# A change to a kernel

A Trainium2 kernel in Tile for eight cores. Each change is traced through the code before it is run; then its result is given, and at the end why.

## The inputs

From the reference program:

~~~python
kernel_name = 'mk_metaformer_d1_conv_nhwc256_r2_977fab'
~~~

The reference program's inputs, by name, type and shape, before any split over the cores:

~~~text
x: bfloat16 [4, 32, 32, 128]
L0_conv_w_offset: bfloat16 [3, 3, 128, 27]
L0_conv_b_offset: bfloat16 [27]
L0_conv_filt: bfloat16 [128, 128, 3, 3]
L0_ffn_gate_w: bfloat16 [128, 8]
L0_ffn_gate_b: bfloat16 [8]
L0_ffn_W1: bfloat16 [8, 128, 256]
L0_ffn_b1: bfloat16 [8, 256]
L0_ffn_W2: bfloat16 [8, 256, 128]
L0_ffn_b2: bfloat16 [8, 128]
~~~

## The kernel

This version passes the check below.

~~~python
import numpy as np
import concourse.bass as bass
from concourse import mybir
F32 = mybir.dt.float32
BF16 = mybir.dt.bfloat16
F16 = mybir.dt.float16
ALU = mybir.AluOpType
ACT = mybir.ActivationFunctionType
CORES = 8
TILES = 4
CHUNKS = 6
E = 8
def input_shard_spec():
    return {"x": (("core_a", "core_b"), None, None, None)}
def kernel(tc, ins, outs):
    nc = tc.nc
    out = outs[0]
    x = ins["x"].rearrange("b h w c -> (b h w) c")
    p = np.arange(128)
    a, w = p // 32, p % 32
    base = np.zeros((128, 27), np.float32)
    base[:, 0:9] = (a + 2)[:, None]
    base[:, 9:18] = w[:, None] + (np.arange(9) % 3)[None, :] - 1
    tie = np.tile(-1e-6 * np.arange(8, dtype=np.float32), (128, 1))
    const_np = np.concatenate(
        [
            np.eye(128, dtype=np.float32),
            base,
            np.tile(np.arange(32, dtype=np.float32), (128, 1)),
            tie,
            a[:, None],
            a[:, None] + 4,
            np.ones((128, 1)),
        ],
        axis=1,
    ).astype(np.float32)
    const_dram = nc.inline_tensor(np.ascontiguousarray(const_np), name="const_tab")
    flags_np = np.full((2, CHUNKS + 1), 1e-6, np.float32)
    flags_np[1, CHUNKS] = 16
    flags_np[0, CHUNKS] = 0
    flags_np[0, 0] = 3e38
    flags_np[1, CHUNKS - 1] = 3e38
    flags_dram = nc.inline_tensor(flags_np, name="flag_tab")
    zeros_dram = nc.inline_tensor(np.zeros((1, 1024), np.float32), name="zero_tab")
    with (
        tc.sbuf_pool(name="cst", bufs=1) as cst,
        tc.sbuf_pool(name="wk", bufs=2) as wk,
        tc.sbuf_pool(name="big", bufs=1) as big,
        tc.psum_pool(name="pA", bufs=1) as pA,
        tc.psum_pool(name="pB", bufs=4) as pB,
        tc.psum_pool(name="pO", bufs=1) as pO,
        tc.psum_pool(name="pC", bufs=2) as pC,
    ):
        nc.scalar.preload_act_table(ACT.Gelu)
        pid = nc.sync.partition_id()
        half = pid % 2
        xl = big.tile([128, CHUNKS, 128], BF16, name="xl")
        flags = cst.tile([128, CHUNKS + 1], F32, name="flags")
        cf = cst.tile([128, 198], F32, name="cf")
        woff = cst.tile([128, 9, 27], BF16, name="woff")
        boff = cst.tile([128, 27], BF16, name="boff")
        filt = cst.tile([128, 1152], BF16, name="filt")
        gw = cst.tile([128, 8], BF16, name="gw")
        gbb = cst.tile([128, 8], BF16, name="gbb")
        gwb = cst.tile([128, 8], BF16, name="gwb")
        w1b = cst.tile([128, 8, 256], BF16, name="w1b")
        b2p = cst.tile([128, 128], BF16, name="b2p")
        w1 = cst.tile([128, 8, 256], BF16, name="w1")
        w2 = cst.tile([128, 8, 2, 128], BF16, name="w2")
        warm = cst.tile([128, 512], BF16, name="warm")
        nc.vector.memset(warm[:], 0.5)
        for i in range(16):
            pw = pB.tile([128, 512], F32, name="pw", tag="B")
            nc.tensor.matmul(pw[:], lhsT=warm[:, 0:128], rhs=warm[:], start=True, stop=True)
        nc.scalar.dma_start(out=cf[:], in_=const_dram[:, :])
        nc.sync.dma_start(
            out=xl[:, 1:5, :], in_=x[bass.ds(half * 512, 512), :].rearrange("(j p) c -> p j c", p=128)
        )
        nc.sync.dma_start(
            out=xl[:, 0:6:5, :],
            in_=x[bass.ds(half * 384, 640), :].rearrange("(g p) c -> p g c", p=128)[:, 0:5:4, :],
        )
        nc.sync.dma_start(out=flags[:], in_=flags_dram[bass.ds(half, 1), :].broadcast_to([128, CHUNKS + 1]))
        nc.scalar.dma_start(out=woff[:], in_=ins["L0_conv_w_offset"].rearrange("i j c o -> c (i j) o"))
        nc.scalar.dma_start(
            out=boff[:], in_=ins["L0_conv_b_offset"].rearrange("(a o) -> a o", a=1).broadcast_to([128, 27])
        )
        nc.sync.dma_start(out=filt[:], in_=ins["L0_conv_filt"].rearrange("f c i j -> f (c i j)"))
        nc.sync.dma_start(out=w1[1:128], in_=ins["L0_ffn_W1"][:, 1:128, :].rearrange("e d h -> d e h"))
        nc.sync.dma_start(
            out=w1b[1:128],
            in_=ins["L0_ffn_W1"][:, 0:1, :].rearrange("e a h -> a e h").broadcast_to([127, 8, 256]),
        )
        nc.sync.dma_start(out=w1[0:1], in_=ins["L0_ffn_b1"].rearrange("(a e) h -> a e h", a=1))
        nc.sync.dma_start(
            out=w1b[0:1].rearrange("a e h -> a (e h)"), in_=zeros_dram[:, :].bitcast(BF16)
        )
        nc.sync.dma_start(out=gw[:], in_=ins["L0_ffn_gate_w"][:, :])
        nc.sync.dma_start(out=gwb[:], in_=ins["L0_ffn_gate_w"][0:1, :].broadcast_to([128, 8]))
        nc.sync.dma_start(
            out=gbb[:], in_=ins["L0_ffn_gate_b"].rearrange("(a o) -> a o", a=1).broadcast_to([128, 8])
        )
        nc.gpsimd.memset(b2p[:], 0.0)
        nc.sync.dma_start(out=b2p[0:8, :], in_=ins["L0_ffn_b2"][:, :])
        nc.sync.dma_start(out=w2[:], in_=ins["L0_ffn_W2"].rearrange("e (k h) d -> h e k d", k=2))
        ident = cst.tile([128, 128], F16, name="ident")
        identb = cst.tile([128, 128], BF16, name="identb")
        basec = cst.tile([128, 27], F32, name="basec")
        mhalf = cst.tile([128, 8], F32, name="mhalf")
        iota = cf[:, 155:187]
        lo_y, hi_y, ones = cf[:, 195:196], cf[:, 196:197], cf[:, 197:198]
        xT = [big.tile([128, CHUNKS, 4, 32], F16, name=f"xT{i}") for i in range(3)]
        xTr = [v[:].rearrange("c j r w -> c (j r) w") for v in xT]
        Z = [[big.tile([128, 3, 128], F16, name=f"Z{ki}_{j}") for j in range(5)] for ki in range(3)]
        filtT = cst.tile([128, 9, 128], F16, name="filtT")
        offA = big.tile([128, TILES, 27], F32, name="offA")
        off = [offA[:, t] for t in range(TILES)]
        mkA = big.tile([128, TILES, 9], F32, name="mkA")
        okA = big.tile([128, TILES, 9], F32, name="okA")
        tres = [big.tile([128, 2, 128], F32, name=f"tres{q}") for q in range(2)]
        res = big.tile([128, TILES, 128], F32, name="res")
        xn2T = [big.tile([128, 2, 128], F16, name=f"xn2T{q}") for q in range(2)]
        xn2s = [big.tile([128, 128], F16, name=f"xn2_{t}") for t in range(TILES)]
        cwp = [big.tile([128, 2, 128], F16, name=f"cwp{q}") for q in range(2)]
        cws = [big.tile([128, 2, 8], F32, name=f"cw{q}") for q in range(2)]
        w1c = cst.tile([128, 8, 256], F16, name="w1c")
        gwc = cst.tile([128, 8], F16, name="gwc")
        gbt = cst.tile([128, 8], F32, name="gbt")
        nc.gpsimd.memset(mhalf[:], -0.5)
        nc.gpsimd.memset(xTr[0][:, :, 0:1], 0.0)
        nc.gpsimd.memset(xTr[2][:, :, 31:32], 0.0)
        nc.gpsimd.tensor_copy(identb[:], cf[:, 0:128])
        GROUPS = [slice(1, 3), slice(3, 5), slice(0, 6, 5)]
        mv = [big.tile([128, 2, 2], F32, name=f"mv{g}") for g in range(3)]
        rs = [big.tile([128, 2], F32, name=f"rs{g}") for g in range(3)]
        nm = [big.tile([128, 2], F32, name=f"nm{g}") for g in range(3)]
        xn = [big.tile([128, 2, 128], F16, name=f"xn{g}") for g in range(3)]
        pxs, sts = [None] * 3, [None] * 3
        def ln_stats(g):
            xg = xl[:, GROUPS[g], :]
            st = wk.tile([128, 2, 6], F32, name="st")
            for i in range(2):
                nc.vector.bn_stats(st[:, i, :], xg[:, i, :])
            sts[g] = st
        def ln_rstd(g):
            for i in range(2):
                nc.vector.bn_aggr(mv[g][:, i, :], sts[g][:, i, :])
            if g < 2:
                nc.vector.tensor_scalar_add(rs[g][:], mv[g][:, :, 1], 1e-6)
            else:
                nc.vector.tensor_tensor(rs[g][:], mv[g][:, :, 1], flags[:, 0:6:5], ALU.add)
            nc.gpsimd.tensor_tensor(rs[g][:], rs[g][:], mhalf[:, 0:2], ALU.pow)
        def ln_norm(g, eng):
            xg = xl[:, GROUPS[g], :]
            nc.vector.scalar_tensor_tensor(nm[g][:], mv[g][:, :, 0], -1.0, rs[g][:], ALU.mult, ALU.mult)
            px = pB.tile([128, 2, 4, 32], F16, name="px", tag="B")
            for i in range(2):
                sc, bi = rs[g][:, i : i + 1], nm[g][:, i : i + 1]
                if eng is nc.scalar and i == 1:
                    nc.scalar.activation(xn[g][:, i, :], xg[:, i, :], ACT.Identity, bias=bi, scale=sc)
                else:
                    nc.vector.tensor_scalar(xn[g][:, i, :], xg[:, i, :], sc, bi, ALU.mult, ALU.add)
            for i in range(2):
                nc.tensor.transpose(px[:, i].rearrange("c r w -> c (r w)"), xn[g][:, i, :], ident[:])
            pxs[g] = px
        def ln_copy(g, copy):
            px, sl = pxs[g], GROUPS[g]
            copy(xT[0][:, sl, :, 1:32], px[:, :, :, 0:31])
            copy(xT[1][:, sl], px[:])
            copy(xT[2][:, sl, :, 0:31], px[:, :, :, 1:32])
        def filt_transposes():
            fv = filt[:].rearrange("f (c k) -> f k c", k=9)
            for g in range(3):
                pt = pB.tile([128, 3, 128], BF16, name="pt", tag="B")
                for k in range(3):
                    nc.tensor.transpose(pt[:, k, :], fv[:, 3 * g + k, :], identb[:])
                nc.scalar.copy(filtT[:, 3 * g : 3 * g + 3, :], pt[:])
        def make_off(t):
            po = pC.tile([128, 27], F32, name="po", tag="C")
            for k in range(9):
                ki, kj = divmod(k, 3)
                r = 4 * t + 3 + ki
                nc.tensor.matmul(
                    po[:],
                    lhsT=xTr[kj][:, r : r + 4, :].rearrange("c r w -> c (r w)"),
                    rhs=woff[:, k, :],
                    start=(k == 0),
                    stop=(k == 8),
                )
            nc.vector.tensor_add(off[t], po[:], basec[:])
            nc.scalar.activation(mkA[:, t], off[t][:, 18:27], ACT.Tanh, scale=0.5)
        def near_mask(t):
            nc.vector.tensor_scalar(okA[:, t], off[t][:, 0:9], lo_y, None, ALU.is_ge)
            nc.vector.scalar_tensor_tensor(okA[:, t], off[t][:, 0:9], hi_y, okA[:, t], ALU.is_le, ALU.mult)
        def make_z(j, ki):
            pz = pB.tile([128, 3, 128], F32, name="pz", tag="B")
            r = 4 * j + 1 + ki
            nc.tensor.matmul(
                pz[:],
                lhsT=xTr[1][:, r : r + 4, :].rearrange("c r w -> c (r w)"),
                rhs=filtT[:, 3 * ki : 3 * ki + 3, :],
                start=True,
                stop=True,
            )
            nc.scalar.copy(Z[ki][j][:], pz[:])
        SEQ = [1, 0, 2, 3]
        SLOT = {t: i % 2 for i, t in enumerate(SEQ)}
        dds = [big.tile([128, 9, 40], F32, name=f"dd{i}") for i in range(2)]
        mks = [big.tile([128, 9], F32, name=f"mk{i}") for i in range(2)]
        hhs = [big.tile([128, 9, 40], F16, name=f"hh{i}") for i in range(2)]
        hys = [big.tile([128, 9, 8, 2], F16, name=f"hy{i}") for i in range(2)]
        def hat_dist(t, eng, ks=slice(0, 9)):
            dd, n = dds[SLOT[t]][:, ks], ks.stop - ks.start
            eng.tensor_tensor(
                dd[:, :, 0:32],
                off[t][:, 9:18][:, ks].unsqueeze(2).to_broadcast([128, n, 32]),
                iota.unsqueeze(1).to_broadcast([128, n, 32]),
                ALU.subtract,
            )
            eng.tensor_tensor(
                dd[:, :, 32:40],
                off[t][:, 0:9][:, ks].unsqueeze(2).to_broadcast([128, n, 8]),
                iota[:, 0:8].unsqueeze(1).to_broadcast([128, n, 8]),
                ALU.subtract,
            )
            nc.scalar.activation(dd, dd, ACT.Abs)
        def hat_mask(t):
            nc.gpsimd.tensor_scalar(mkA[:, t], mkA[:, t], 0.5, 0.5, ALU.mult, ALU.add)
            nc.gpsimd.tensor_tensor(mks[SLOT[t]][:], mkA[:, t], okA[:, t], ALU.mult)
        def hat_weights(t, ks=slice(0, 9)):
            hh, hy, n = hhs[SLOT[t]][:, ks], hys[SLOT[t]][:, ks], ks.stop - ks.start
            nc.vector.tensor_scalar(hh, dds[SLOT[t]][:, ks], 1.0, -1.0, ALU.min, ALU.add)
            nc.vector.tensor_tensor(
                hy,
                hh[:, :, 32:40].unsqueeze(3).to_broadcast([128, n, 8, 2]),
                mks[SLOT[t]][:, ks].unsqueeze(2).unsqueeze(3).to_broadcast([128, n, 8, 2]),
                ALU.mult,
            )
        STEPS = [(t, ki) for t in SEQ for ki in range(3)]
        STs, pss, Ss, pcs = {}, {}, {}, {}
        def products(t, ki):
            hh, hy = hhs[SLOT[t]], hys[SLOT[t]]
            ST = wk.tile([128, 3, 8, 16, 2], F16, name="ST", bufs=4)
            for kj in (2, 0, 1):
                k = 3 * ki + kj
                eng = nc.gpsimd if kj == 2 and ki < 2 and (t, ki) != STEPS[0] else nc.vector
                eng.tensor_tensor(
                    ST[:, kj],
                    hy[:, k].unsqueeze(2).to_broadcast([128, 8, 16, 2]),
                    hh[:, k, 0:32].rearrange("p (a b) -> p a b", b=2).unsqueeze(1).to_broadcast([128, 8, 16, 2]),
                    ALU.mult,
                )
            STs[t, ki] = ST
        def transposes(t, ki):
            ps = pB.tile([128, 3, 2, 128], F16, name="ps", tag="B")
            for kj in range(3):
                for ch in range(2):
                    nc.tensor.transpose(
                        ps[:, kj, ch, :],
                        STs[t, ki][:, kj, 4 * ch : 4 * ch + 4].rearrange("p a b c -> p (a b c)"),
                        ident[:],
                    )
            s = wk.tile([128, 3, 2, 128], F16, name="S", bufs=4)
            if ki < 2:
                nc.scalar.copy(s[:], ps[:])
            else:
                nc.vector.tensor_copy(s[:], ps[:])
            Ss[t, ki] = s
        def gather(t, ki):
            if ki == 0:
                pcs[t] = pO.tile([128, 128], F32, name="pc", tag="O")
            for kj in range(3):
                for ch in range(2):
                    nc.tensor.matmul(
                        pcs[t][:],
                        lhsT=Ss[t, ki][:, kj, ch, :],
                        rhs=Z[ki][t + ch][:, kj, :],
                        start=(ki == 0 and kj == 0 and ch == 0),
                        stop=(ki == 2 and kj == 2 and ch == 1),
                    )
        ln2 = {}
        def residual(t):
            q, i = divmod(t, 2)
            nc.vector.tensor_add(tres[q][:, i, :], pcs[t][:], res[:, t, :])
        def ln2_stats(t):
            q, i = divmod(t, 2)
            tr = tres[q][:, i, :]
            st2 = wk.tile([128, 6], F32, name="st2")
            mv2 = wk.tile([128, 2], F32, name="mv2")
            nc.vector.bn_stats(st2[:], tr)
            nc.vector.bn_aggr(mv2[:], st2[:])
            rs2 = wk.tile([128, 1], F32, name="rs2")
            nc.vector.tensor_scalar_add(rs2[:], mv2[:, 1:2], 1e-5)
            nc.gpsimd.tensor_tensor(rs2[:], rs2[:], mhalf[:, 0:1], ALU.pow)
            ln2[t] = (mv2, rs2)
        def ln2_norm(t):
            q, i = divmod(t, 2)
            mv2, rs2 = ln2[t]
            nm2 = wk.tile([128, 1], F32, name="nm2")
            nc.vector.scalar_tensor_tensor(nm2[:], mv2[:, 0:1], -1.0, rs2[:], ALU.mult, ALU.mult)
            nc.vector.tensor_scalar(
                xn2s[t][:, 1:128], tres[q][:, i, 1:128], rs2[:], nm2[:], ALU.mult, ALU.add
            )
        def ln2_transpose(t):
            q, i = divmod(t, 2)
            pt2 = pA.tile([128, 128], F16, name="pt2", tag="A")
            nc.tensor.transpose(pt2[:], xn2s[t][:], ident[:])
            nc.scalar.copy(xn2T[q][:, i, :], pt2[:])
        lgs = [big.tile([128, 2, 8], F32, name=f"lg{q}") for q in range(2)]
        m8s = [big.tile([128, 2, 8], F32, name=f"m8{q}") for q in range(2)]
        ths = [big.tile([128, 2, 8], F32, name=f"th{q}") for q in range(2)]
        def gate_a(q):
            pg = pA.tile([128, 2, 8], F32, name="pg", tag="A")
            for i in range(2):
                nc.tensor.matmul(pg[:, i, :], lhsT=xn2T[q][:, i, :], rhs=gwc[:], start=True, stop=True)
            lg, m8, th = lgs[q], m8s[q], ths[q]
            nc.vector.tensor_tensor(lg[:], pg[:], gbt[:].unsqueeze(1).to_broadcast([128, 2, 8]), ALU.add)
            for i in range(2):
                nc.vector.max(m8[:, i, :], lg[:, i, :])
            z = wk.tile([128, 2, 8], F32, name="z")
            nc.vector.tensor_tensor(z[:], lg[:], m8[:, :, 0:1].to_broadcast([128, 2, 8]), ALU.subtract)
            nc.scalar.activation(th[:], z[:], ACT.Tanh, scale=0.5)
        def gate_b(q):
            lg, m8, th = lgs[q], m8s[q], ths[q]
            den = wk.tile([128, 2, 8], F32, name="den")
            nc.vector.tensor_scalar(den[:], th[:], -1.0, 1.0, ALU.mult, ALU.add)
            nc.vector.reciprocal(den[:], den[:])
            ex = wk.tile([128, 2, 8], F32, name="ex")
            nc.vector.scalar_tensor_tensor(ex[:], th[:], 1.0, den[:], ALU.add, ALU.mult)
            sm = wk.tile([128, 2], F32, name="sm")
            nc.vector.reduce_sum(sm[:], ex[:], axis=mybir.AxisListType.X)
            nc.vector.reciprocal(sm[:], sm[:])
            sel = wk.tile([128, 2, 8], F32, name="sel")
            for i in range(2):
                nc.vector.tensor_scalar(
                    sel[:, i, :], lg[:, i, :], m8[:, i, 1:2], sm[:, i : i + 1], ALU.is_ge, ALU.mult
                )
            nc.vector.tensor_mul(cws[q][:], sel[:], ex[:])
            nc.gpsimd.tensor_copy(cwp[q][:, :, 0:8], cws[q][:])
        paccs, cwTs = {}, {}
        def expert_bias(q):
            pct = pA.tile([128, 2, 128], F16, name="pct", tag="A")
            for i in range(2):
                nc.tensor.transpose(pct[:, i, :], cwp[q][:, i, :], ident[:])
            cwTs[q] = wk.tile([128, 2, 128], F16, name="cwT")
            nc.vector.tensor_copy(cwTs[q][:], pct[:])
        hs, mines = {}, {}
        def ffn_up(t, g):
            ph = pB.tile([128, 2, 2, 128], F32, name="ph", tag="B")
            for j in range(2):
                for kc in range(2):
                    nc.tensor.matmul(
                        ph[:, j, kc, :],
                        lhsT=w1c[:, 2 * g + j, 128 * kc : 128 * kc + 128],
                        rhs=xn2T[t // 2][:, t % 2, :],
                        start=True,
                        stop=True,
                    )
            h = wk.tile([128, 2, 2, 128], BF16, name="h", bufs=8)
            nc.scalar.activation(h[:], ph[:], ACT.Gelu)
            hs[t, g] = h
        def ffn_down(t, gs):
            q, i = divmod(t, 2)
            n = 2 * len(gs)
            py = pB.tile([128, n, 128], F32, name="py", tag="B")
            for j in range(n):
                h = hs[t, gs[j // 2]]
                for kc in range(2):
                    nc.tensor.matmul(
                        py[:, j, :],
                        lhsT=h[:, j % 2, kc, :],
                        rhs=w2[:, 2 * gs[0] + j, kc, :],
                        start=(kc == 0),
                        stop=(kc == 1),
                    )
            return py
        def ffn_sum(t, gs, last):
            q, i = divmod(t, 2)
            n = 2 * len(gs)
            py = ffn_down(t, gs)
            ys = wk.tile([128, n, 128], F16, name="ys", bufs=3)
            nc.vector.tensor_tensor(
                ys[:], py[:], cws[q][:, i, 2 * gs[0] : 2 * gs[0] + n].unsqueeze(2).to_broadcast([128, n, 128]), ALU.mult
            )
            for j in range(n):
                nc.tensor.matmul(
                    paccs[t][:], lhsT=ident[:], rhs=ys[:, j, :], start=False, stop=(last and j == n - 1)
                )
        ov = out.rearrange("b h w c -> (b h w) c").rearrange("(r t p) c -> p t r c", r=8, t=TILES, p=128)
        def far_samples():
            bad = big.tile([128, TILES, 9], F32, name="bad")
            nc.vector.tensor_mul(bad[:], mkA[:], okA[:])
            nc.vector.tensor_sub(bad[:], mkA[:], bad[:])
            ya = big.tile([128, TILES, 9], F32, name="ya")
            for t in range(TILES):
                for ki in range(3):
                    nc.vector.tensor_scalar(
                        ya[:, t, 3 * ki : 3 * ki + 3],
                        off[t][:, 3 * ki : 3 * ki + 3],
                        flags[:, CHUNKS : CHUNKS + 1],
                        float(ki - 3 + 4 * t),
                        ALU.add,
                        ALU.add,
                    )
            hxa = big.tile([128, TILES, 9, 32], F16, name="hxa")
            for t in range(TILES):
                dx = wk.tile([128, 9, 32], F32, name="dx")
                nc.vector.tensor_tensor(
                    dx[:],
                    off[t][:, 9:18].unsqueeze(2).to_broadcast([128, 9, 32]),
                    iota.unsqueeze(1).to_broadcast([128, 9, 32]),
                    ALU.subtract,
                )
                nc.scalar.activation(dx[:], dx[:], ACT.Abs)
                nc.vector.tensor_scalar(hxa[:, t], dx[:], 1.0, -1.0, ALU.min, ALU.add)
            with tc.For_i(0, 8) as c:
                xc = wk.tile([128, 128], BF16, name="xc")
                nc.sync.dma_start(out=xc[:], in_=x[bass.ds(c * 128, 128), :])
                stc = wk.tile([128, 6], F32, name="stc")
                mvc = wk.tile([128, 2], F32, name="mvc")
                nc.vector.bn_stats(stc[:], xc[:])
                nc.vector.bn_aggr(mvc[:], stc[:])
                rsc = wk.tile([128, 1], F32, name="rsc")
                nc.vector.tensor_scalar_add(rsc[:], mvc[:, 1:2], 1e-6)
                nc.gpsimd.tensor_tensor(rsc[:], rsc[:], mhalf[:, 0:1], ALU.pow)
                nmc = wk.tile([128, 1], F32, name="nmc")
                nc.vector.scalar_tensor_tensor(nmc[:], mvc[:, 0:1], -1.0, rsc[:], ALU.mult, ALU.mult)
                xnc = wk.tile([128, 128], F16, name="xnc")
                nc.vector.tensor_scalar(xnc[:], xc[:], rsc[:], nmc[:], ALU.mult, ALU.add)
                pxc = pA.tile([128, 128], F16, name="pxc", tag="A")
                nc.tensor.transpose(pxc[:], xnc[:], ident[:])
                xcT = wk.tile([128, 128], F16, name="xcT")
                nc.vector.tensor_copy(xcT[:], pxc[:])
                zc = wk.tile([128, 9, 128], F16, name="zc")
                for ki in range(3):
                    pz = pB.tile([128, 3, 128], F32, name="pzc", tag="B")
                    nc.tensor.matmul(
                        pz[:], lhsT=xcT[:], rhs=filtT[:, 3 * ki : 3 * ki + 3, :], start=True, stop=True
                    )
                    nc.scalar.copy(zc[:, 3 * ki : 3 * ki + 3, :], pz[:])
                for t in range(TILES):
                    dy = wk.tile([128, 9, 4], F32, name="dy")
                    nc.vector.tensor_tensor(
                        dy[:],
                        ya[:, t].unsqueeze(2).to_broadcast([128, 9, 4]),
                        iota[:, 0:4].unsqueeze(1).to_broadcast([128, 9, 4]),
                        ALU.subtract,
                    )
                    nc.scalar.activation(dy[:], dy[:], ACT.Abs)
                    nc.vector.tensor_scalar(dy[:], dy[:], 1.0, -1.0, ALU.min, ALU.add)
                    hyc = wk.tile([128, 9, 4], F16, name="hyc")
                    nc.vector.tensor_tensor(
                        hyc[:], dy[:], bad[:, t].unsqueeze(2).to_broadcast([128, 9, 4]), ALU.mult
                    )
                    pf = pC.tile([128, 128], F32, name="pf", tag="C")
                    for ki in range(3):
                        SF = wk.tile([128, 3, 4, 32], F16, name="SF")
                        for kj in range(3):
                            k = 3 * ki + kj
                            nc.vector.tensor_tensor(
                                SF[:, kj],
                                hyc[:, k].unsqueeze(2).to_broadcast([128, 4, 32]),
                                hxa[:, t, k].unsqueeze(1).to_broadcast([128, 4, 32]),
                                ALU.mult,
                            )
                        psf = pB.tile([128, 3, 128], F16, name="psf", tag="B")
                        for kj in range(3):
                            nc.tensor.transpose(
                                psf[:, kj, :], SF[:, kj].rearrange("p a b -> p (a b)"), ident[:]
                            )
                        sf = wk.tile([128, 3, 128], F16, name="sf")
                        nc.scalar.copy(sf[:], psf[:])
                        for kj in range(3):
                            k = 3 * ki + kj
                            nc.tensor.matmul(
                                pf[:], lhsT=sf[:, kj, :], rhs=zc[:, k, :], start=(k == 0), stop=(k == 8)
                            )
                    nc.vector.tensor_add(res[:, t, :], res[:, t, :], pf[:])
                nc.vector.tensor_scalar_add(ya[:], ya[:], -4.0)
        ENG = mybir.EngineType
        with tc.manual_schedule(engines={ENG.DVE, ENG.Activation, ENG.Pool, ENG.PE}):
            ln_stats(0)
            ln_rstd(0)
            ln_stats(1)
            nc.vector.tensor_copy(ident[:], cf[:, 0:128])
            ln_rstd(1)
            nc.gpsimd.tensor_tensor(basec[:], cf[:, 128:155], boff[:], ALU.add)
            ln_norm(0, nc.scalar)
            ln_copy(0, nc.scalar.copy)
            ln_stats(2)
            filt_transposes()
            ln_norm(1, nc.vector)
            ln_rstd(2)
            ln_copy(1, nc.vector.tensor_copy)
            nc.gpsimd.tensor_copy(res[:], xl[:, 1:5, :])
            make_off(1)
            hat_dist(1, nc.vector, slice(0, 3))
            hat_dist(1, nc.vector, slice(3, 9))
            near_mask(1)
            hat_mask(1)
            make_z(1, 0)
            make_z(2, 0)
            hat_weights(1, slice(0, 3))
            products(1, 0)
            hat_weights(1, slice(3, 9))
        def ffn_consts():
            tc.keep_in_program_order(nc.gpsimd.tensor_tensor(gbt[:], cf[:, 187:195], gbb[:], ALU.add))
            tc.keep_in_program_order(nc.gpsimd.tensor_tensor(gwc[:], gw[:], gwb[:], ALU.subtract))
            for t in range(TILES):
                nc.gpsimd.memset(xn2s[t][:, 0:1], 1.0)
            for q in range(2):
                nc.gpsimd.memset(cwp[q][:], 0.0)
        def make_w1c(e, eng):
            tc.keep_in_program_order(
                eng.tensor_tensor(w1c[:, e, :], w1[:, e, :], w1b[:, e, :], ALU.subtract)
            )
        cnt = cst.tile([128, 1], F32, name="cnt")
        near = cst.tile([1, 1], mybir.dt.int32, name="near")
        def count_near():
            nc.vector.reduce_sum(cnt[:], okA[:].rearrange("p t k -> p (t k)"), axis=mybir.AxisListType.X)
            pn = pA.tile([1, 1], F32, name="pn", tag="A")
            nc.tensor.matmul(pn[:], lhsT=cnt[:], rhs=ones, start=True, stop=True)
            nc.vector.tensor_copy(near[:], pn[:])
        def step(g):
            t, ki = STEPS[g]
            idx = g // 3
            nxt = SEQ[idx + 1] if idx < 3 else None
            prv = SEQ[idx - 1] if idx else None
            if g + 1 < len(STEPS):
                products(*STEPS[g + 1])
            transposes(t, ki)
            if g:
                gather(*STEPS[g - 1])
            for zj, zk in {
                0: [(1, 1), (2, 1)],
                1: [(1, 2), (2, 2), (0, 0)],
                2: [(0, 1), (0, 2)],
            }.get(g, [({1: 3, 2: 4}[idx], ki)] if idx in (1, 2) else []):
                if g == 1 and zj == 0:
                    make_off(0)
                    near_mask(0)
                    hat_dist(0, nc.gpsimd)
                    hat_mask(0)
                make_z(zj, zk)
            if g == 0:
                ln_norm(2, nc.vector)
                ln_copy(2, nc.scalar.copy)
            elif g == 1:
                make_off(2)
                make_off(3)
                hat_weights(0)
            elif g == 2:
                near_mask(2)
                near_mask(3)
                count_near()
            elif nxt is not None and ki == 0:
                hat_dist(nxt, nc.gpsimd)
                hat_mask(nxt)
            elif nxt is not None and ki == 1:
                hat_weights(nxt)
            if prv is not None:
                if ki == 1:
                    residual(prv)
                    ln2_stats(prv)
                if ki == 2:
                    ln2_norm(prv)
                    ln2_transpose(prv)
            if g == 4:
                ffn_consts()
            if 1 <= g <= 8:
                make_w1c(g - 1, nc.vector)
        def ffn_begin(t, gs):
            for g in gs:
                ffn_up(t, g)
        def ffn_first(t):
            paccs[t] = pC.tile([128, 128], F32, name="pacc", tag="C")
            nc.tensor.matmul(paccs[t][:], lhsT=cwTs[t // 2][:, t % 2, :], rhs=b2p[:], start=True, stop=False)
            ffn_sum(t, [0, 1], False)
        def ffn_end(t):
            q, i = divmod(t, 2)
            mine = big.tile([128, 128], BF16, name=f"mine{t}")
            mines[t] = mine
            if t != SEQ[-1]:
                ffn_sum(t, [2, 3], True)
                nc.vector.tensor_add(mine[:], paccs[t][:], tres[q][:, i, :])
            else:
                ffn_sum(t, [2], True)
                acc = wk.tile([128, 128], F32, name="acc")
                nc.vector.tensor_add(acc[:], paccs[t][:], tres[q][:, i, :])
                py = ffn_down(t, [3])
                for j in range(2):
                    nc.vector.scalar_tensor_tensor(
                        (mine if j else acc)[:], py[:, j, :], cws[q][:, i, 6 + j : 7 + j], acc[:], ALU.mult, ALU.add
                    )
        IF_STEP = 4
        for g in range(12):
            if g == IF_STEP:
                inside = nc.values_load(near[:], min_val=0, max_val=128 * 9 * TILES)
                with tc.If(inside < 128 * 9 * TILES):
                    far_samples()
            step(g)
            if g == 9:
                ffn_begin(1, [0])
                gate_a(0)
            if g == 10:
                ffn_begin(1, [1])
                gate_b(0)
                expert_bias(0)
            if g == 11:
                ffn_first(1)
                ffn_begin(1, [2, 3])
        gather(*STEPS[11])
        residual(3)
        ln2_stats(3)
        everys = {t: big.tile([128, CORES, 128], BF16, name=f"every{t}") for t in SEQ}
        with tc.collective(
            replica_groups=[list(range(8))], shared_outs=[everys[t][:] for t in SEQ], sems=TILES
        ) as cc:
            incs = {}
            def receive(k):
                t = SEQ[k]
                cc.wait_inc(cc.sems[k], incs[t], acquire=[everys[t][:]])
                nc.sync.dma_start(out=ov[:, t], in_=everys[t][:])
            def share(k):
                t = SEQ[k]
                incs[t] = cc.remote_dma_broadcast_einops(
                    everys[t][:], mines[t][:], remote_sem=cc.sems[k], repeat="R p f -> S p R f"
                )
            ffn_end(1)
            ln2_norm(3)
            ln2_transpose(3)
            share(0)
            ffn_begin(0, [0, 1])
            gate_a(1)
            ffn_first(0)
            gate_b(1)
            ffn_begin(0, [2, 3])
            expert_bias(1)
            ffn_end(0)
            receive(0)
            share(1)
            ffn_begin(2, [0, 1])
            ffn_first(2)
            ffn_begin(2, [2, 3])
            ffn_end(2)
            receive(1)
            share(2)
            ffn_begin(3, [0, 1])
            ffn_first(3)
            ffn_begin(3, [2, 3])
            ffn_end(3)
            receive(2)
            share(3)
            receive(3)
~~~

## The check

Each version is built for the chip and then run in the instruction-level simulator with its race detector on. The run must end, and the outputs must be finite and agree with the reference within bounds. A version can fail by a data race, a semaphore race, a deadlock, NaN or inf, wrong values, a read of memory that it has not written, or a refusal by the build. The simulator fills memory that was never written with NaN and refuses most reads of bytes that still belong to an earlier tile. Tile gives a tile its slot at its first write; tiles of one tag take their slots in the order in which the code first writes them, while other ready work may be reordered; a deadlock over slots is found when the kernel is built.

## Change 1, to the kernel above

~~~diff
--- before.py
+++ after.py
@@ -48,8 +48,7 @@
         tc.sbuf_pool(name="big", bufs=1) as big,
         tc.psum_pool(name="pA", bufs=1) as pA,
         tc.psum_pool(name="pB", bufs=4) as pB,
-        tc.psum_pool(name="pO", bufs=1) as pO,
-        tc.psum_pool(name="pC", bufs=2) as pC,
+        tc.psum_pool(name="pO", bufs=3) as pO,
     ):
         nc.scalar.preload_act_table(ACT.Gelu)
         pid = nc.sync.partition_id()
@@ -113,6 +112,8 @@
         xTr = [v[:].rearrange("c j r w -> c (j r) w") for v in xT]
         Z = [[big.tile([128, 3, 128], F16, name=f"Z{ki}_{j}") for j in range(5)] for ki in range(3)]
         filtT = cst.tile([128, 9, 128], F16, name="filtT")
+        SEQ = [1, 2, 0, 3]
+        POS = {t: divmod(i, 2) for i, t in enumerate(SEQ)}
         offA = big.tile([128, TILES, 27], F32, name="offA")
         off = [offA[:, t] for t in range(TILES)]
         mkA = big.tile([128, TILES, 9], F32, name="mkA")
@@ -176,7 +177,7 @@
                     nc.tensor.transpose(pt[:, k, :], fv[:, 3 * g + k, :], identb[:])
                 nc.scalar.copy(filtT[:, 3 * g : 3 * g + 3, :], pt[:])
         def make_off(t):
-            po = pC.tile([128, 27], F32, name="po", tag="C")
+            po = pO.tile([128, 27], F32, name="po", tag="O")
             for k in range(9):
                 ki, kj = divmod(k, 3)
                 r = 4 * t + 3 + ki
@@ -203,7 +204,6 @@
                 stop=True,
             )
             nc.scalar.copy(Z[ki][j][:], pz[:])
-        SEQ = [1, 0, 2, 3]
         SLOT = {t: i % 2 for i, t in enumerate(SEQ)}
         dds = [big.tile([128, 9, 40], F32, name=f"dd{i}") for i in range(2)]
         mks = [big.tile([128, 9], F32, name=f"mk{i}") for i in range(2)]
@@ -280,10 +280,10 @@
                     )
         ln2 = {}
         def residual(t):
-            q, i = divmod(t, 2)
+            q, i = POS[t]
             nc.vector.tensor_add(tres[q][:, i, :], pcs[t][:], res[:, t, :])
         def ln2_stats(t):
-            q, i = divmod(t, 2)
+            q, i = POS[t]
             tr = tres[q][:, i, :]
             st2 = wk.tile([128, 6], F32, name="st2")
             mv2 = wk.tile([128, 2], F32, name="mv2")
@@ -294,7 +294,7 @@
             nc.gpsimd.tensor_tensor(rs2[:], rs2[:], mhalf[:, 0:1], ALU.pow)
             ln2[t] = (mv2, rs2)
         def ln2_norm(t):
-            q, i = divmod(t, 2)
+            q, i = POS[t]
             mv2, rs2 = ln2[t]
             nm2 = wk.tile([128, 1], F32, name="nm2")
             nc.vector.scalar_tensor_tensor(nm2[:], mv2[:, 0:1], -1.0, rs2[:], ALU.mult, ALU.mult)
@@ -302,7 +302,7 @@
                 xn2s[t][:, 1:128], tres[q][:, i, 1:128], rs2[:], nm2[:], ALU.mult, ALU.add
             )
         def ln2_transpose(t):
-            q, i = divmod(t, 2)
+            q, i = POS[t]
             pt2 = pA.tile([128, 128], F16, name="pt2", tag="A")
             nc.tensor.transpose(pt2[:], xn2s[t][:], ident[:])
             nc.scalar.copy(xn2T[q][:, i, :], pt2[:])
@@ -352,7 +352,7 @@
                     nc.tensor.matmul(
                         ph[:, j, kc, :],
                         lhsT=w1c[:, 2 * g + j, 128 * kc : 128 * kc + 128],
-                        rhs=xn2T[t // 2][:, t % 2, :],
+                        rhs=xn2T[POS[t][0]][:, POS[t][1], :],
                         start=True,
                         stop=True,
                     )
@@ -360,7 +360,7 @@
             nc.scalar.activation(h[:], ph[:], ACT.Gelu)
             hs[t, g] = h
         def ffn_down(t, gs):
-            q, i = divmod(t, 2)
+            q, i = POS[t]
             n = 2 * len(gs)
             py = pB.tile([128, n, 128], F32, name="py", tag="B")
             for j in range(n):
@@ -375,7 +375,7 @@
                     )
             return py
         def ffn_sum(t, gs, last):
-            q, i = divmod(t, 2)
+            q, i = POS[t]
             n = 2 * len(gs)
             py = ffn_down(t, gs)
             ys = wk.tile([128, n, 128], F16, name="ys", bufs=3)
@@ -452,7 +452,7 @@
                     nc.vector.tensor_tensor(
                         hyc[:], dy[:], bad[:, t].unsqueeze(2).to_broadcast([128, 9, 4]), ALU.mult
                     )
-                    pf = pC.tile([128, 128], F32, name="pf", tag="C")
+                    pf = pO.tile([128, 128], F32, name="pf", tag="O")
                     for ki in range(3):
                         SF = wk.tile([128, 3, 4, 32], F16, name="SF")
                         for kj in range(3):
@@ -477,32 +477,6 @@
                             )
                     nc.vector.tensor_add(res[:, t, :], res[:, t, :], pf[:])
                 nc.vector.tensor_scalar_add(ya[:], ya[:], -4.0)
-        ENG = mybir.EngineType
-        with tc.manual_schedule(engines={ENG.DVE, ENG.Activation, ENG.Pool, ENG.PE}):
-            ln_stats(0)
-            ln_rstd(0)
-            ln_stats(1)
-            nc.vector.tensor_copy(ident[:], cf[:, 0:128])
-            ln_rstd(1)
-            nc.gpsimd.tensor_tensor(basec[:], cf[:, 128:155], boff[:], ALU.add)
-            ln_norm(0, nc.scalar)
-            ln_copy(0, nc.scalar.copy)
-            ln_stats(2)
-            filt_transposes()
-            ln_norm(1, nc.vector)
-            ln_rstd(2)
-            ln_copy(1, nc.vector.tensor_copy)
-            nc.gpsimd.tensor_copy(res[:], xl[:, 1:5, :])
-            make_off(1)
-            hat_dist(1, nc.vector, slice(0, 3))
-            hat_dist(1, nc.vector, slice(3, 9))
-            near_mask(1)
-            hat_mask(1)
-            make_z(1, 0)
-            make_z(2, 0)
-            hat_weights(1, slice(0, 3))
-            products(1, 0)
-            hat_weights(1, slice(3, 9))
         def ffn_consts():
             tc.keep_in_program_order(nc.gpsimd.tensor_tensor(gbt[:], cf[:, 187:195], gbb[:], ALU.add))
             tc.keep_in_program_order(nc.gpsimd.tensor_tensor(gwc[:], gw[:], gwb[:], ALU.subtract))
@@ -523,9 +497,6 @@
             nc.vector.tensor_copy(near[:], pn[:])
         def step(g):
             t, ki = STEPS[g]
-            idx = g // 3
-            nxt = SEQ[idx + 1] if idx < 3 else None
-            prv = SEQ[idx - 1] if idx else None
             if g + 1 < len(STEPS):
                 products(*STEPS[g + 1])
             transposes(t, ki)
@@ -533,51 +504,68 @@
                 gather(*STEPS[g - 1])
             for zj, zk in {
                 0: [(1, 1), (2, 1)],
-                1: [(1, 2), (2, 2), (0, 0)],
-                2: [(0, 1), (0, 2)],
-            }.get(g, [({1: 3, 2: 4}[idx], ki)] if idx in (1, 2) else []):
-                if g == 1 and zj == 0:
-                    make_off(0)
-                    near_mask(0)
-                    hat_dist(0, nc.gpsimd)
-                    hat_mask(0)
+                1: [(1, 2), (2, 2)],
+                2: [(3, 0)],
+                3: [(3, 1)],
+                4: [(3, 2)],
+                5: [(0, 0)],
+                6: [(0, 1)],
+                7: [(0, 2)],
+                8: [(4, 0)],
+                9: [(4, 1)],
+                10: [(4, 2)],
+            }.get(g, []):
                 make_z(zj, zk)
-            if g == 0:
+            if g == 1:
+                hat_weights(2)
                 ln_norm(2, nc.vector)
-                ln_copy(2, nc.scalar.copy)
-            elif g == 1:
-                make_off(2)
+            elif g == 2:
+                ln_copy(2, nc.vector.tensor_copy)
+                nc.gpsimd.tensor_copy(res[:], xl[:, 1:5, :])
+            elif g == 3:
+                make_off(0)
                 make_off(3)
+                near_mask(0)
+                hat_dist(0, nc.gpsimd)
+                hat_mask(0)
+                near_mask(3)
+            elif g == 4:
+                count_near()
                 hat_weights(0)
-            elif g == 2:
-                near_mask(2)
-                near_mask(3)
-                count_near()
-            elif nxt is not None and ki == 0:
-                hat_dist(nxt, nc.gpsimd)
-                hat_mask(nxt)
-            elif nxt is not None and ki == 1:
-                hat_weights(nxt)
-            if prv is not None:
-                if ki == 1:
-                    residual(prv)
-                    ln2_stats(prv)
-                if ki == 2:
-                    ln2_norm(prv)
-                    ln2_transpose(prv)
-            if g == 4:
+            elif g == 5:
+                residual(1)
+                ln2_stats(1)
+            elif g == 6:
                 ffn_consts()
-            if 1 <= g <= 8:
-                make_w1c(g - 1, nc.vector)
+                ln2_norm(1)
+                ln2_transpose(1)
+                hat_dist(3, nc.gpsimd)
+                hat_mask(3)
+            elif g == 7:
+                hat_weights(3)
+                residual(2)
+                ln2_stats(2)
+            elif g == 8:
+                ln2_norm(2)
+                ln2_transpose(2)
+            elif g == 10:
+                residual(0)
+                ln2_stats(0)
+            elif g == 11:
+                ln2_norm(0)
+                ln2_transpose(0)
+            if 5 <= g <= 8:
+                make_w1c(2 * g - 10, nc.vector)
+                make_w1c(2 * g - 9, nc.vector)
         def ffn_begin(t, gs):
             for g in gs:
                 ffn_up(t, g)
         def ffn_first(t):
-            paccs[t] = pC.tile([128, 128], F32, name="pacc", tag="C")
-            nc.tensor.matmul(paccs[t][:], lhsT=cwTs[t // 2][:, t % 2, :], rhs=b2p[:], start=True, stop=False)
+            paccs[t] = pO.tile([128, 128], F32, name="pacc", tag="O")
+            nc.tensor.matmul(paccs[t][:], lhsT=cwTs[POS[t][0]][:, POS[t][1], :], rhs=b2p[:], start=True, stop=False)
             ffn_sum(t, [0, 1], False)
         def ffn_end(t):
-            q, i = divmod(t, 2)
+            q, i = POS[t]
             mine = big.tile([128, 128], BF16, name=f"mine{t}")
             mines[t] = mine
             if t != SEQ[-1]:
@@ -592,9 +580,40 @@
                     nc.vector.scalar_tensor_tensor(
                         (mine if j else acc)[:], py[:, j, :], cws[q][:, i, 6 + j : 7 + j], acc[:], ALU.mult, ALU.add
                     )
-        IF_STEP = 4
+        ENG = mybir.EngineType
+        early = tc.manual_schedule(engines={ENG.DVE, ENG.Activation, ENG.Pool, ENG.PE})
+        early.__enter__()
+        ln_stats(0)
+        ln_rstd(0)
+        ln_stats(1)
+        nc.vector.tensor_copy(ident[:], cf[:, 0:128])
+        ln_rstd(1)
+        nc.gpsimd.tensor_tensor(basec[:], cf[:, 128:155], boff[:], ALU.add)
+        ln_norm(0, nc.scalar)
+        ln_copy(0, nc.scalar.copy)
+        ln_stats(2)
+        ln_norm(1, nc.vector)
+        filt_transposes()
+        ln_rstd(2)
+        ln_copy(1, nc.vector.tensor_copy)
+        make_off(1)
+        hat_dist(1, nc.vector, slice(0, 3))
+        hat_dist(1, nc.vector, slice(3, 9))
+        near_mask(1)
+        hat_mask(1)
+        make_off(2)
+        hat_dist(2, nc.gpsimd)
+        make_z(1, 0)
+        make_z(2, 0)
+        near_mask(2)
+        hat_weights(1, slice(0, 3))
+        products(1, 0)
+        hat_weights(1, slice(3, 9))
+        hat_mask(2)
+        IF_STEP = 5
         for g in range(12):
             if g == IF_STEP:
+                early.__exit__(None, None, None)
                 inside = nc.values_load(near[:], min_val=0, max_val=128 * 9 * TILES)
                 with tc.If(inside < 128 * 9 * TILES):
                     far_samples()
@@ -630,19 +649,19 @@
             ln2_norm(3)
             ln2_transpose(3)
             share(0)
-            ffn_begin(0, [0, 1])
+            ffn_begin(2, [0, 1])
             gate_a(1)
-            ffn_first(0)
+            ffn_first(2)
             gate_b(1)
-            ffn_begin(0, [2, 3])
+            ffn_begin(2, [2, 3])
             expert_bias(1)
-            ffn_end(0)
+            ffn_end(2)
             receive(0)
             share(1)
-            ffn_begin(2, [0, 1])
-            ffn_first(2)
-            ffn_begin(2, [2, 3])
-            ffn_end(2)
+            ffn_begin(0, [0, 1])
+            ffn_first(0)
+            ffn_begin(0, [2, 3])
+            ffn_end(0)
             receive(1)
             share(2)
             ffn_begin(3, [0, 1])
~~~

### Trace

1. The hunks, in the diff's order:
   - Pools: `pC` (2 banks) is dropped and `pO` goes from 1 buffer to 3.
   - `SEQ` moves up as `[1, 2, 0, 3]`, with `POS = {1:(0,0), 2:(0,1), 0:(1,0), 3:(1,1)}`.
   - `po`, `pf` and `pacc` change from tag "C" to tag "O", which they share with `pc`.
   - The `divmod(t, 2)` lookups become `POS[t]` for `tres`, `xn2T`, `cws` and `cwTs`.
   - The early block moves down, and its `manual_schedule` stays open through steps 0 to 4. In it, `ln_norm(1)` precedes `filt_transposes`, and `make_off(2)`, `hat_dist(2)`, `near_mask(2)` and `hat_mask(2)` are added.
   - `step` gets an explicit table, the `res` copy moves to step 2, and `make_w1c` runs two per step at 5..8.
   - `IF_STEP` goes from 4 to 5.
   - The collective processes tiles 1, 2, 0, 3.

2. PSUM space and names. The banks are 1+4+3 = 8 per partition, and the PSUM page of the Trainium skill gives 8. Every user of `pC` (`po`, `pf`, `pacc`) is renamed. `idx`, `nxt` and `prv` are removed and the new `step` reads none of them. `POS` is defined before the functions that use it are called. No SBUF tile is added.

3. Can tag "O" run out of its 3 slots? The first writes in code order are po1, po2 (early), pc1 (step 1, `gather(1,0)`), po0, po3 (step 3), pc2 (step 4), pf (in the If), pc0 (step 7), pc3 (step 10), then pacc1, pacc2, pacc0, pacc3.
   - Each `po` is freed by `nc.vector.tensor_add(off[t], po[:], basec[:])` in the same call. At step 3 pc1, po0 and po3 make at most 3.
   - At step 4, pc1 and pc2 make 2.
   - In the If, pc1 (read by `residual(1)` at step 5) and pc2 (read at step 7) stay live, leaving one slot. Each `pf` is freed by `nc.vector.tensor_add(res[:, t, :], res[:, t, :], pf[:])` before the next is needed, so one slot serves all four tiles of a trip.
   - Step 7: pc2 and pc0. Step 10: pc0 and pc3, with `residual(0)` later in that step. Step 11: pc3 and pacc1.
   - In the collective `ffn_end(t)` reads each pacc before the next `ffn_first`.
   Would pc2 be forced onto pc1's slot? A strict rotation would do that, but slots come from a free pool, so pc2 takes one that a `po` released.

4. Tag "B" with 4 slots under program order. px1 is now held across three `pt` tiles until `ln_copy(1)`: four at most, and each `pt` has its own `nc.scalar.copy` on the next line. px2 is written at step 1 and read at step 2; between them come `ps` (1,2) and `pz` (3,0), each copied out at once. At the If no B tile is live. Tag "A" has one slot: pn (step 4) is read by the copy to `near`, and pxc comes after it; pt2 at 6, 8 and 11, pg at the tail of 9 and pct at the tail of 10 each have their readers directly behind them.

5. Could the longer manual region make engines wait in a circle? Each engine keeps code order in it, so a circle needs an instruction whose producer or slot release stands later in the code. ST has 4 buffers: (2,1) is written at step 3, and (1,0) was last read at step 0. S has 4: (2,1) at step 4 needs the (1,0) buffer, last read by `gather(1,0)` at step 1. `hat_weights(2)` at step 1 needs `hat_dist(2)` and `hat_mask(2)`, both early, and `hat_mask(2)` follows `near_mask(2)`. SP is outside the list, and its loads stand before the region. No later producer is found. `early.__exit__` runs at g = 5, ahead of `values_load`.

6. Are rows of `xT` present when they are read? Chunks 1, 2 come from group 0, chunks 3, 4 from group 1, and chunks 0, 5 from group 2, copied at step 2.
   - `make_off(1)` reads rows 7..14 and `make_off(2)` rows 11..18: chunks 1 to 4 only, after `ln_copy(1)`.
   - `make_off(0)` reads rows 3..8 and `make_off(3)` rows 15..20, at step 3 after group 2.
   - `make_z(3, ki)` reads rows 13..18, in chunks 3 and 4, from step 2.
   - `make_z(0, ki)` reads rows 1..6 from step 5, and `make_z(4, ki)` rows 17..22 from step 8.
   Row 1 and row 22 lie inside the 24 rows.

7. Is each `Z` written before its gather? Tile 1 gathers at 1, 2, 3, with Z1 and Z2 made early, at 0 and at 1. Tile 2 gathers at 4, 5, 6, with Z3 made at 2, 3, 4. Tile 0 gathers at 7, 8, 9, with Z0 made at 5, 6, 7. Tile 3 gathers at 10, 11 and after the loop, with Z4 made at 8, 9, 10. All stand earlier in code.

8. Hat buffers. `SLOT` is 1→0, 2→1, 0→0, 3→1. Slot 0: `hat_weights(0)` at step 4 follows `products(1,2)` at step 1, and `products(0,0)` comes at step 5. Slot 1: `hat_dist(3)` at 6 follows `hat_weights(2)` at 1; `hat_weights(3)` at 7 follows `products(2,2)` at 4; `products(3,0)` comes at 8. None reads a weight too soon.

9. The If. `count_near` at step 4 follows `near_mask` of 1, 2 (early) and 0, 3 (step 3), so all of `okA` is written. `res` is filled at step 2, may be added to in the If, and is first read at step 5. `far_samples` reads `mkA[:, 3]` while `hat_mask(3)` runs only at step 6, so in a taken branch tile 3 would use the raw Tanh value. Is that new? The old table had `hat_mask(3)` at step 6 (g = 6, `nxt` = 3) with the If at 4, and tiles 0..2 are masked by the If now. On any inputs that take the branch, the old order fed tile 3 the same raw value, so its result there is not altered; only masking of tile 2 improves.

10. The accumulation of pc2 is open across the If: `gather(2,0)` ran at step 4 with start, and `gather(2,1)` follows at 5. Could `pf` with `start=(k == 0)` clear pc2's bits? The PSUM page says a first matmul clears its own 2 KiB bank only, and tiles are padded to a bank, so pf lies in another bank.

11. The tail. `xn2T[0]` is filled by `ln2_transpose(1)` at 6 and `(2)` at 8 before `gate_a(0)` at 9; `xn2T[1]` by 0 at 11 and by 3 before `gate_a(1)`. `cws[q][:, i]` and `cwTs` are indexed by the same `POS`. No tile access keeps the old `divmod(t, 2)`. `ffn_consts` opens step 6 before `ln2_norm(1)`. `make_w1c` gives 0..7 over steps 5..8, before `ffn_up` at 9. `share(k)` sends `mines[SEQ[k]]` right after `ffn_end` of 1, 2, 0, 3, and `receive(k)` uses that same order and `incs[t]`.

12. New operands. `ln_copy(2, nc.vector.tensor_copy)` reads fp16 PSUM on VectorE, which may read any dtype there, and writes SBUF. `hat_dist(2, nc.gpsimd)` touches `off`, `iota` and `dds`, all SBUF, so GpSimd meets no PSUM. Legal.

13. Weighing. No fault is found. The riskiest new accesses are the shared tag "O" across the If and px2 held over a step; the first closes with the `pf` read into `res` and the free pool, the second with `ln_copy(2, nc.vector.tensor_copy)` inside four slots. What remains is how the builder treats manual order together with slots. The forecast is a pass.

Verdict before the run: it passes the check (chance of passing: 86 in 100).

### Result

The version deadlocked.

~~~text
concourse.bass_interp.DeadlockException: Deadlock detected!
Tile pf_623 (needed by I-544, BassTileConditionalBlock from kernel.py::618) is waiting for a slot of tag 'O' of pool 'pO' (bufs=3); only 2 of that tag's slots are held (by pc_398, pc_513), but this control-flow block can't start until as many are free as its body uses.
If the tiles on a line above must be live at the same time, raise bufs= for their tag or give some of them another tag.
Core 0, ins I-811, InstMatmult from kernel.py::258 deadlocked waiting for instruction I-796, InstMatmult from kernel.py::468 to start in instruction I-811
Core 0, ins I-812, InstMatmult from kernel.py::258 deadlocked waiting for instruction I-796, InstMatmult from kernel.py::468 to start in instruction I-812
Core 0, ins I-812, InstMatmult from kernel.py::258 deadlocked waiting for instruction I-811, InstMatmult from kernel.py::258 to start in instruction I-812
Core 0, ins I-813, InstMatmult from kernel.py::258 deadlocked waiting for instruction I-812, InstMatmult from kernel.py::258 to start in instruction I-813
Core 0, ins I-814, InstMatmult from kernel.py::258 deadlocked waiting for instruction I-813, InstMatmult from kernels/tile_own_e
~~~

## Trying a fix

The message says that pf_623 needs tag 'O' (bufs=3), that pc_398 and pc_513 hold two slots, and that the control-flow block starts only when as many are free as its body uses. The holders are pc1 and pc2: `gather` wrote both by step 4, and `residual(1)` and `residual(2)` read them at steps 5 and 7, behind the If at 5. One slot is free. The body writes four `pf` tiles, so it likely claims more than one, up to all three. The change set this off with `pf = pO.tile(...)`. The instruction list is cut. A repair needs a tag with nothing live across the If. Tag "A" has one buffer, so the body can claim only one; `pn` is read before the If, and `pxc` before the first `pf`. Only `pf` is allocated from "O" inside a block.

~~~diff
--- before.py
+++ after.py
@@ -453,5 +453,5 @@
                         hyc[:], dy[:], bad[:, t].unsqueeze(2).to_broadcast([128, 9, 4]), ALU.mult
                     )
-                    pf = pO.tile([128, 128], F32, name="pf", tag="O")
+                    pf = pA.tile([128, 128], F32, name="pf", tag="A")
                     for ki in range(3):
                         SF = wk.tile([128, 3, 4, 32], F16, name="SF")
~~~

The block no longer asks for tag "O", so pc1 and pc2 may stay live across it. Inside, `pxc` is copied to `xcT` before any `pf`, and each `pf` is added into `res` before the next, so one "A" slot serves in code order. PSUM stays at 1+4+3 = 8 banks. The remaining risk is a second fault hidden by this one: a tag "B" tile still live at the If, or the wider manual region. The recount finds neither. Chance of passing: 86 in 100.

The patched version passed the check.

The run confirms that the build needs no "O" slot for the block and that nothing else fails; it was not run on a chip. The patch removes the deadlock from the build, whichever way the branch goes. The check's inputs may not take the branch, so the pass may not exercise the body. How many slots the body claimed stays unprinted; with one of three free and the block held back, it was at least two. A tag with nothing live across the If was one way to a repair, not a need: a tag with as many free slots as the body uses would satisfy the rule too. It gives up `pf` in `pO`, and with one "A" slot each `pf` waits for the previous one's read. Tag "B" looks possible too, untested.

## Why change 1 failed

A block has to find free, before it starts, the slots that its body uses; this rule is the message's own. Waiting longer frees none: `residual` reads each `pc` together with `res[:, t, :]`, which the If writes, so it must follow the If. Before the change `pf` sat in `pC`, where no tile was live at the If; tile 1's `pc` was in `pO`.

On a chip. The build stops while the instructions are being ordered, so no program exists and nothing reaches a chip.

The trace in hindsight. Step 3 went wrong: "so one slot serves all four tiles of a trip". It found the two live `pc` tiles and the single free slot, then assumed that the body could recycle that slot as straight-line code does. It never asked what a block needs before it starts, nor whether a `pc` could be freed first. Step 5 looked for circles only inside the manual region and stopped at its exit. Step 13 repeats step 3's error where it says of tag "O" that it "closes with the `pf` read into `res` and the free pool".

Step 6 miscounted: `make_off(1)` reads rows 7..12 and `make_off(2)` rows 11..16, not up to 14 and 18; the chunk conclusion stands. Step 9's "only masking of tile 2 improves" is false: the old `step(3)` already ran `hat_mask(2)`, so tiles 0, 1 and 2 are masked before the If in both. Step 11's "right after `ffn_end`" is inexact: `ln2_norm(3)` and `ln2_transpose(3)` stand before `share(0)`, and a `receive` stands before each later `share`; the order of the tiles is as it says. The patched version leaves the raw tile 3 value in a taken branch as it was (not run as a fault).

To carry over. When a tile allocated inside an If moves to a tag shared with tiles outside it, count which of that tag's slots are live at the If and check whether their last readers depend on what the If writes. Slots recycled inside the body cannot be assumed to lower what the block needs free before it starts.
